# A change to a kernel

A Trainium2 kernel in raw Bass. Each change is traced through the code before it is run; then its result is given, and at the end why.

## The inputs

From the reference program:

~~~python
kernel_name = 'mk_prb_d1_jaxref_r8_9cd6d6'
~~~

The reference program's inputs, by name, type and shape:

~~~text
L0_attn_x: float32 [32, 256, 128]
L0_attn_W_x: float32 [256, 128]
L0_attn_b_x: float32 [256]
L0_attn_W_g: float32 [256, 128]
L0_attn_b_g: float32 [256]
L0_attn_conv_w: float32 [256, 1, 3]
L0_attn_conv_b: float32 [256]
L0_attn_A_raw: float32 [256, 16]
L0_attn_B_ssm: float32 [256, 16]
L0_attn_C_ssm: float32 [256, 16]
L0_attn_W_dt: float32 [256, 128]
L0_attn_b_dt: float32 [256]
L0_attn_W_out: float32 [128, 256]
L0_attn_b_out: float32 [128]
L0_attn_ln_g: float32 [128]
L0_attn_ln_b: float32 [128]
L0_ffn_W1: float32 [8, 128, 512]
L0_ffn_b1: float32 [8, 512]
L0_ffn_W2: float32 [8, 512, 128]
L0_ffn_b2: float32 [8, 128]
~~~

## The kernel

This version passes the check below. Parts that the changes do not touch are left out, as marked.

~~~python
from contextlib import ExitStack
import concourse.bass as bass
from concourse import mybir
ALU = mybir.AluOpType
ACT = mybir.ActivationFunctionType
AX_X = mybir.AxisListType.X
F32 = mybir.dt.float32
F32R = mybir.dt.float32r
BF16 = mybir.dt.bfloat16
I32 = mybir.dt.int32
U32 = mybir.dt.uint32
P = 128
Q = 32
NQ = P // Q
FT = 256
EPS = 1e-5
SOFT = 20.0
DT_MIN, DT_MAX = 0.001, 2.0
ROUND = 12582912.0
def ssm_moe_layer(nc, x, W_x, b_x, W_g, b_g, conv_w, conv_b, A_raw, B_ssm, C_ssm, W_dt, b_dt,
                  W_out, b_out, ln_g, ln_b, W1, b1, W2, b2, out):
    B, L, D = x.shape
    H, S = A_raw.shape
    E, _, DFF = W1.shape
    assert D == P and H % P == 0 and DFF % P == 0 and L % P == 0
    NTOK = B * L
    NT = NTOK // P
    HB = H // P
    KB = DFF // P
    NC = L // Q
    BC = B * NC
    CH = 512
    NCH = NTOK // CH
    TPC = CH // P
    NG = P // NQ
    NPAIR = HB * NG // 2
    PPB = NG // 2
    MAXT = (NTOK + E * (FT - 1)) // FT
    ROWS = (MAXT + 3) * FT
    PIECES = [0, NT // 8, NT // 2, NT]
    QT = len(PIECES) - 1
    NACT = [6, 12, 23]
    XT8 = NT // 8
    GB = 4
    NGATE = B // GB
    FH = FT // P
    CUT = [0, 4, 6, 8, 10, 12, 14, 16]
    NF = len(CUT) - 1
    NYP = 8
    NLOW = 3
    with ExitStack() as ctx:
        def sb(name, shape, dt=F32):
            return ctx.enter_context(nc.sbuf_tensor(name, shape, dt))
        def sem(name):
            return ctx.enter_context(nc.semaphore(name))
        xs_dram = nc.dram_tensor("sorted_tokens", [ROWS, D], F32).ap()
        ys_dram = nc.dram_tensor("sorted_outputs", [ROWS, D], F32).ap()
        xn_dram = nc.dram_tensor("normalised_tokens", [NTOK, D], F32).ap()
        RA = sb("RA", [P, NTOK])
        RB = sb("RB", [P, HB, NTOK])
        RC = sb("RC", [P, HB, NTOK])
        XN = RA[:, :].rearrange("p (t d) -> p t d", d=D)
        UT = [RA[:, :].rearrange("p (g c) -> p g c", g=NG), RC[:, 0, :].rearrange("p (g c) -> p g c", g=NG)]
        YT = [RC[:, 1, :], RA[:, :]]
        INTRA = RB[:, 0, 0:NTOK // 2].rearrange("p (g m) -> p g m", m=2 * Q)
        NGRP = HB * NG
        INJ = RB[:, 1, 0:NGRP * NQ * S].rearrange("p (g m) -> p g m", m=NQ * S)
        READ = RB[:, 1, NGRP * NQ * S:NGRP * NQ * S + NPAIR * P].rearrange("p (r m) -> p r m", m=P)
        RR = sb("RR", [P, 7 * CH], F32R)
        NSLOT = 4
# ... lines 71 to 73 left out
        needr = sb("needr", [1, MAXT + 3], I32)
        xh = [RR[:, s * CH:(s + 1) * CH] for s in range(2)]
        xl = [RR[:, (2 + s) * CH:(3 + s) * CH] for s in range(2)]
        PW = RR[:, 4 * CH:4 * CH + 2 * 3 * HB * P].rearrange("p (v j m) -> p v j m", v=2, m=P)
        W1h = [RR[:, o * DFF:(o + 1) * DFF] for o in (0, 1, 4)]
        W1l = [RR[:, o * DFF:(o + 1) * DFF] for o in (2, 3, 5)]
        XT = sb("XT", [P, 2 * FT], F32R)
        XTX = sb("XTX", [P, 4 * FT])
        XTF, XSIN = XTX[:, 0:2 * FT], XTX[:, 2 * FT:4 * FT]
        NTT = MAXT + 3
        TEXP = 25
        assert TEXP < NTOK // FT
        AR = sb("AR", [P, 11 * CH])
        ZERO = AR[:, 0:2 * CH]
        mb = [AR[:, (2 + s) * CH:(3 + s) * CH] for s in range(2)]
        eb = [AR[:, (4 + s) * CH:(5 + s) * CH] for s in range(2)]
        junk = AR[:, 6 * CH:7 * CH]
        W2S = [AR[:, s * DFF:(s + 1) * DFF].rearrange("p (k d) -> p k d", k=KB) for s in range(3)]
        RAWX = sb("RAWX", [P, DFF])
        W1RAW = [AR[:, 3 * CH:4 * CH], AR[:, 9 * CH:10 * CH], AR[:, 10 * CH:11 * CH], RAWX[:, :]]
        def raw_slot(k):
            return k + 1 if k < 2 else 0 if k % 2 == 0 else 3
        def raw_loads(k):
            return sum(raw_slot(j) == raw_slot(k) for j in range(k + 1))
        HID = [AR[:, (4 + 2 * n) * CH:(6 + 2 * n) * CH].rearrange("p (k t) -> p k t", k=KB) for n in range(2)]
        YSB = AR[:, 8 * CH:9 * CH]
        TG = AR[:, 9 * CH:11 * CH]
        identity = sb("identity", [P, P])
        vrows = sb("vrows", [8 + E * KB, P])
        VC = sb("VC", [P, 8 + E * KB])
# ... lines 104 to 125 left out
        acc1 = sb("acc1", [P, HB, NCH])
        acc2 = sb("acc2", [P, HB, NCH])
        sumx = sb("sumx", [P, NCH])
        sumt = sb("sumt", [P, 1])
        dtv = sb("dtv", [P, HB, 2])
        mean = sb("mean", [P, NT])
        rstd = sb("rstd", [P, NT])
# ... lines 133 to 136 left out
        epst, softc, c15, rnd = (consts[:, n:n + 1] for n in range(4))
        cmask = sb("cmask", [P, B * NC], BF16)
        A32 = sb("A32", [P, NPAIR])
        AP2 = sb("AP2", [P, 2, NPAIR])
        half4 = sb("half4", [P, 2, NQ])
        half = sb("half", [P, 2])
        jv = sb("jv", [P, Q + 1])
        jr = sb("jr", [P, Q])
        VG = (1, 3, 11, 12, 13, 15)
        def scaled(g):
            by_v = sum(v <= g for v in VG)
            return g + 1 - by_v, by_v
        wmean = sb("wmean", [P, HB + 1])
        fs = [[sb(f"fs{n}_{k}", [P, 16]) for n in range(5)] for k in range(3)]
        o = [0]
        def carve(region, n, dt=F32):
            a = region[:, o[0]:o[0] + n]
            o[0] += n
            return a if dt == F32 else a.bitcast(dt)
        RC1 = RC[:, 1, :]
        WRAW = carve(RC1, (3 * HB + HB) * D).rearrange("p (j d) -> p j d", d=D)
        WT = carve(RC1, 3 * HB * P)
        WOP = carve(RC1, HB * P).rearrange("p (b h) -> p b h", b=HB)
        ST = carve(RC1, NT * 6).rearrange("p (t k) -> p t k", k=6)
# ... lines 161 to 163 left out
        OH = carve(RC1, E * NT // 2, BF16)
        PI = carve(RC1, E * NT)
        PA = carve(RC1, E * NT)
        ONE = carve(RC1, E * NT)
        NUL = carve(RC1, P // 2, BF16)
        ONEB = carve(RC1, P // 2, BF16)
# ... lines 170 to 175 left out
        EX = carve(RC1, NS2).rearrange("p (b s j) -> p b s j", b=HB, s=S)
        ER = carve(RC1, HB * S * Q).rearrange("p (b s j) -> p b s j", b=HB, s=S)
        KP = carve(RC1, HB * (2 * Q - 1)).rearrange("p (b j) -> p b j", b=HB)
        TA = carve(RC1, HB * (Q + 1) * Q)
        TB = carve(RC1, HB * (Q + 1) * Q)
        D0 = [AR[:, 0:2 * BC], RAWX[:, :]]
        SX = [AR[:, 2 * (n + 1) * BC:2 * (n + 2) * BC] for n in range(2)]
        NDUO = NPAIR // 2
        DPB = PPB // 2
        TB8 = 8
        NB8 = NT // TB8
        TC = TB8 * D
        def batch(region, k):
            return region[:, k * TC:(k + 1) * TC].rearrange("p (t d) -> p t d", d=D)
        NAR = NB8 // 2
        GA = [batch(AR[:, 3 * CH:], n) for n in range(NAR)] + [batch(RB[:, 0, NTOK // 2:], n) for n in range(NB8 - NAR)]
        TH = NTOK // 4
        VV = [batch(RB[:, 1, o4:], k) for o4 in (0, 2 * TH, TH, 3 * TH) for k in range(2)]
        assert NB8 == 8 and NG * P == NTOK // 2 and NG * NQ * S == NTOK // 4 and PPB * P == NTOK // 4
        PS = ctx.enter_context(nc.psum_tensor("PS", [P, 8, 512], F32))
        ps = [PS[:, n, :] for n in range(8)]
        XB = [batch(RC[:, 1, :], NB8 - NAR + n) for n in range(NAR - 1)] + [batch(XTX[:, :], 0)] + [batch(RB[:, 0, :], n) for n in range(NB8 - NAR)]
        def vpsum(t):
            return ps[(t // 4) % 8][:, (t % 4) * D:(t % 4 + 1) * D]
        def vv(t):
            return VV[t // TB8][:, t % TB8, :]
# ... lines 202 to 258 left out
        s_asp = sem("a_softplus_input")
        s_asq = sem("a_softplus_done")
        s_earg = sem("exponents_ready")
        s_eexp = sem("decays_ready")
        s_jv = sem("iotas_ready")
        s_mat = sem("matrices_ready")
        s_w1 = [sem(f"w1_loaded_{s}") for s in range(4)]
        s_w2 = [sem(f"w2_loaded_{s}") for s in range(3)]
        s_ws = sem("w1_split")
        s_b2 = sem("b2_pair_ready")
        s_xs = sem("sorted_tile_loaded")
        s_tt = sem("sorted_tile_transposed")
        s_xtr = sem("sorted_tile_in_place")
# ... lines 272 to 299 left out
        ZR = 2 * CH // D
        XSR = ROWS // P
        NZ = -(-XSR // ZR)
        YR = (ROWS - NTOK) // P
        NY = -(-YR // ZR)
# ... lines 305 to 314 left out
        NSMALL = len(small)
        def slot(i):
            return bass.ds((i & 1) * FT, FT)
        def tile_of(region, i):
            return region[:, slot(i)].rearrange("p (h d) -> p h d", h=FH)
        def gate_cols(n):
            return slice(n * GB * L, (n + 1) * GB * L)
        def expert_bounds(eng):
            eng.wait_ge(s_bnd, 1)
            return [0, *nc.values_load_multi_w_load_instructions(tsi[0:1, :], engines=(eng.engine,), min_val=1, max_val=MAXT)[1]]
        block = ctx.enter_context(nc.Block())
        @block.sync
        def _(sp):
# ... lines 328 to 333 left out
            for n in range(NZ):
                w = min(ZR, XSR - n * ZR) * D
                sp.dma_start(xs_z[:, n * ZR * D:n * ZR * D + w], ZERO[:, 0:w]).then_inc(s_fill, 16)
            for n in range(NY):
                w = min(ZR, YR - n * ZR) * D
                sp.dma_start(ys_dram[NTOK:ROWS, :].rearrange("(p r) d -> p (r d)", p=P)[:, n * ZR * D:n * ZR * D + w],
                             ZERO[:, 0:w]).then_inc(s_fily, 16)
            for k in range(2):
                sp.dma_start(W1RAW[raw_slot(k)], W1[k]).then_inc(s_w1[raw_slot(k)], 16)
            sp.wait_ge(s_nrm, QT)
            sp.wait_ge(s_nra, QT)
            def store_xn(c):
                if c >= 2:
                    sp.wait_ge(s_xt[c % 2], c // 2)
                sp.dma_start(xn_v[:, c * TPC:(c + 1) * TPC, :], XN[:, c * TPC:(c + 1) * TPC, :]).then_inc(s_xnd, 16)
            def load_w1(k):
                sp.dma_start(W1RAW[raw_slot(k)], W1[k % E]).then_inc(s_w1[raw_slot(k)], 16)
            def load_w2(k):
                sp.dma_start(W2S[k % 3], W2[k % E].rearrange("(k p) d -> p k d", p=P)).then_inc(s_w2[k % 3], 16)
                sp.dma_start(b2s[:, k % 3, :], b2[k % E:k % E + 1, :].broadcast_to([P, D])).then_inc(s_w2[k % 3], 16)
            for c in range(6):
                store_xn(c)
# ... lines 356 to 361 left out
            def wait_rows(i):
                sp.wait_ge(s_ready, sp.value_load(needr[0:1, i], min_val=1, max_val=NT))
            def load_tile(t):
                for q in range(NQ):
                    part = xs_v[q][t] if isinstance(t, int) else xs_v[q][bass.ds(t, 1)].rearrange("o b k a -> b (o k) a")
                    sp.dma_start(XSIN[Q * q:Q * q + Q, slot(t)].rearrange("p (k a) -> p k a", a=Q), part).then_inc(s_xs, 16)
            wait_rows(slice(0, 1))
            load_tile(0)
            sp.wait_ge(s_fill, 16 * NZ)
            sp.wait_ge(s_fily, 16 * NY)
            for s in range(2):
                load_w2(s)
            wait_rows(slice(1, 2))
            sp.wait_ge(s_xs, 16 * NQ)
            load_tile(1)
            for c in range(12, NCH):
                store_xn(c)
            sp.wait_ge(s_tt, 1)
            wait_rows(slice(2, 3))
            sp.wait_ge(s_xs, 2 * 16 * NQ)
            load_tile(2)
            for hb in range(HB):
# ... lines 384 to 388 left out
            for g in range(E):
# ... lines 390 to 398 left out
                with sp.Fori(bounds[g], bounds[g + 1]) as i:
                    sp.wait_ge(s_xs, i * (16 * NQ) + 3 * 16 * NQ)
                    sp.sem_inc(s_step2, 1)
                    sp.wait_ge(s_tt, i + 2)
                    sp.sem_inc(s_step2, 1)
                    wait_rows(bass.ds(i + 3, 1))
                    sp.sem_inc(s_step2, 1)
                    load_tile(i + 3)
# ... lines 407 to 409 left out
                    sp.sem_inc(s_step2, 1)
                    sp.dma_start(ys_v[bass.ds(i, 1)].rearrange("o p h d -> p (o h) d"), tile_of(YSB, i)).then_inc(s_yst, 16)
            def load_x(n):
                sp.dma_start(XB[n], x_v[:, n * TB8:(n + 1) * TB8, :]).then_inc(s_xg[n], 16)
            def load_xn(n):
                sp.dma_start(VV[n], xn_v[:, n * TB8:(n + 1) * TB8, :]).then_inc(s_xr[n], 16)
            sp.wait_ge(s_xs, bounds[E] * (16 * NQ) + 3 * 16 * NQ)
            sp.sem_inc(s_step2, 1)
            sp.wait_ge(s_tt, bounds[E] + 3)
# ... lines 419 to 447 left out
        def _(pool):
            nc.gpsimd.memset(ZERO, 0.0).then_inc(s_zero, 1)
            nc.gpsimd.iota(jv[:, :], [[1, Q + 1]], base=0, channel_multiplier=0,
                           allow_small_or_imprecise_dtypes=True).then_inc(s_jv, 1)
            nc.gpsimd.iota(jr[:, :], [[-1, Q]], base=Q - 1, channel_multiplier=0,
                           allow_small_or_imprecise_dtypes=True).then_inc(s_jv, 1)
            nc.gpsimd.memset(identity[:, :], 0.0).then_inc(s_const, 1)
            nc.gpsimd.memset(NUL, 0.0).then_inc(s_const, 1)
            nc.gpsimd.memset(cmask[:, :], 1.0).then_inc(s_const, 1)
# ... lines 457 to 497 left out
            def low_part(i):
                pool.wait_ge(s_xtr, i + 1)
                nc.gpsimd.tensor_tensor(XT[:, FT:2 * FT], XTF[:, slot(i)], XT[:, 0:FT].bitcast(F32), ALU.subtract
                                        ).then_inc(s_xlo, 1)
# ... lines 502 to 546 left out
        def _(act):
# ... lines 548 to 553 left out
            def quarter(q):
                act.wait_ge(s_lnv, q + 1)
                c = slice(PIECES[q], PIECES[q + 1])
                nc.scalar.activation(lt[5][:, c], lt[1][:, c], ACT.Ln, bias=epst).then_inc(s_act, 1)
                act.wait_ge(s_act, q + 1)
                nc.scalar.activation(rstd[:, c], lt[5][:, c], ACT.Exp, scale=-0.5).then_inc(s_lny, 1)
            def high(s, i):
                act.wait_ge(s_xt[s], i + 1)
                if not isinstance(i, int) or i:
                    act.wait_ge(s_pr[2][HB - 1], i * 2 + (s - 1))
                nc.scalar.activation(xh[s], ps[s], ACT.Copy, accum_out=sumx[:, bass.ds(i * 2 + s, 1)]).then_inc(s_hi[s], 1)
            def normalise(q):
                act.wait_ge(s_nmr, q + 1)
                for t in range(PIECES[q + 1] - NACT[q], PIECES[q + 1]):
                    if t == NT - 12:
                        high(0, 0)
                        high(1, 0)
                    ins = nc.scalar.activation(XN[:, t, :], XN[:, t, :], ACT.Identity, scale=rstd[:, t:t + 1],
                                               bias=nmr[:, t:t + 1])
                ins.then_inc(s_nra, 1)
            def weights():
                act.wait_ge(s_wt, 4 * HB)
                PWH = PW[:, 0, :, :].rearrange("p j m -> p (j m)")
                for b, n in ((0, 4 * P), (1, 2 * P)):
                    w = slice(b * 4 * P, b * 4 * P + n)
                    nc.scalar.activation(WT[:, w], ps[b][:, 0:n], ACT.Copy).then_inc(s_wr, 1)
                    nc.scalar.activation(PWH[:, w], ps[b][:, 0:n], ACT.Copy).then_inc(s_wh, 1)
                nc.scalar.activation(WoT[:, :, :].rearrange("p b d -> p (b d)"), ps[3][:, 2 * P:4 * P], ACT.Copy).then_inc(s_wo, 1)
# ... lines 582 to 589 left out
            def gate_input(c):
                for hb in range(HB):
                    act.wait_ge(s_pr[2][hb], c + 1)
                    nc.scalar.activation(RC[:, hb, bass.ds(c * CH, CH)], ps[6 + hb], ACT.Identity,
                                         bias=bg[:, hb:hb + 1]).then_inc(s_ge[hb], 1)
            def softplus(c, blocks=range(HB)):
                for hb in blocks:
                    act.wait_ge(s_min[hb], c + 1)
                    nc.scalar.activation(eb[hb], mb[hb], ACT.Exp).then_inc(s_exp[hb], 1)
                    act.wait_ge(s_exp[hb], c + 1)
                    nc.scalar.activation(eb[hb], eb[hb], ACT.Ln, bias=1.0, accum_out=acc1[:, hb, bass.ds(c, 1)]
                                         ).then_inc(s_ln[hb], 1)
# ... lines 602 to 621 left out
            def high_weights(k):
                act.wait_ge(s_w1[raw_slot(k)], 16)
                nc.scalar.activation(W1h[k], W1RAW[raw_slot(k)], ACT.Copy).then_inc(s_wsh, 1)
            high_weights(0)
            act.wait_ge(s_tt, 1)
            nc.scalar.activation(XT[:, 0:FT], XTF[:, 0:FT], ACT.Copy).then_inc(s_xtr, 1)
            softplus(NCH - 1, [0])
            act.wait_ge(s_pr[2][HB - 1], NCH)
# ... lines 630 to 633 left out
            NPIECE = HB * NGATE
            RCF = RC[:, :, :].rearrange("p b t -> p (b t)")
            def gate_piece(n):
                z = RCF[:, bass.ds(n * (GB * L), GB * L)]
                nc.scalar.activation(z, z, ACT.Tanh, scale=0.5).then_inc(s_sig, 1)
            def place_tile(i):
                act.wait_ge(s_tt, i + 1)
                act.wait_ge(s_xlo, i)
                nc.scalar.activation(XT[:, 0:FT], XTF[:, slot(i)], ACT.Copy).then_inc(s_xtr, 1)
            for hb in range(HB):
                act.wait_ge(s_ge[hb], NCH)
                act.wait_ge(s_ln[hb], NCH)
            for g in range(E):
# ... lines 647 to 655 left out
                with act.Fori(bounds[g], bounds[g + 1]) as i:
                    for n in range(2):
                        e = (g + n) % E
                        for k in range(KB):
                            if k % 2 == 0:
                                act.wait_ge(s_m1[n], i * KB + (k + 2))
                            nc.scalar.activation(HID[n][:, k, :], ps[2 * n + k // 2][:, (k % 2) * FT:(k % 2 + 1) * FT],
                                                 ACT.Relu, bias=B1C[:, e, k:k + 1]).then_inc(s_re[n], 1)
                    place_tile(i + 1)
                    if g < 2:
                        with act.If(i < NPIECE):
                            gate_piece(nc.s_assert_within(i, 0, NPIECE - 1, skip_runtime_bounds_check_because="the If"))
                    with act.If(i == TEXP):
                        act.wait_ge(s_earg, 1)
                        nc.scalar.activation(EX, EX, ACT.Exp).then_inc(s_eexp, 1)
                        nc.scalar.activation(ER, ER, ACT.Exp).then_inc(s_eexp, 1)
                    act.wait_ge(s_m2, i + 1)
                    act.wait_ge(s_yst, i * 16 + 16)
                    for h in range(FH):
                        ins = nc.scalar.activation(YSB[:, bass.ds((i & 1) * FT + h * D, D)], ps[5 + h][:, 0:D], ACT.Copy, scale=0.5)
                    ins.then_inc(s_ysb, 1)
            def decay(q):
                if q >= 2:
                    act.wait_ge(s_scan, q - 1)
                for k in range(2):
                    r = 2 * q + k
                    nc.scalar.activation(D0[q % 2][:, k * BC:(k + 1) * BC], cmask[:, :], ACT.Identity,
                                         scale=A32[:, r:r + 1]).then_inc(s_d0, 1)
# ... lines 684 to 694 left out
            def scale_groups(k):
                act.wait_ge(s_fr, k + 1)
                for g in range(CUT[k], CUT[k + 1]):
                    if g in VG:
                        continue
                    for t in range(4 * g, 4 * g + 4):
                        j = t - 4 * CUT[k]
                        ins = nc.scalar.activation(vv(t), vpsum(t), ACT.Copy, scale=fs[k % 3][3][:, j:j + 1])
                    ins.then_inc(s_fn, 1)
# ... lines 704 to 721 left out
        def _(dve):
            count = [0]
            def link(ins):
                count[0] += 1
                ins.then_inc(s_dve, 1)
                dve.wait_ge(s_dve, count[0])
            V = nc.vector
# ... lines 729 to 739 left out
            def refine(v, y, a, b_):
                link(V.tensor_tensor(a, y, y, ALU.mult))
                link(V.tensor_tensor(b_, a, v, ALU.mult))
                link(V.tensor_scalar(a, b_, -0.5, 1.5, ALU.mult, ALU.add))
                link(V.tensor_tensor(y, y, a, ALU.mult))
            def variance(st, m, v, t1, t2):
                V.tensor_tensor(m, st[:, :, 1], st[:, :, 4], ALU.add)
                V.tensor_tensor(t1, st[:, :, 1], st[:, :, 4], ALU.subtract)
                link(V.tensor_tensor(v, st[:, :, 2], st[:, :, 5], ALU.add))
                link(V.scalar_tensor_tensor(t2, t1, 0.25, t1, ALU.mult, ALU.mult))
                V.tensor_scalar(m, m, 0.5, None, ALU.mult)
                link(V.scalar_tensor_tensor(t1, v, 1.0 / D, t2, ALU.mult, ALU.add))
# ... lines 752 to 768 left out
            def scales(q):
                c = slice(PIECES[q], PIECES[q + 1])
                link(V.tensor_tensor(xd[:, c, :], XN[:, c, 0:2], mean[:, c].rearrange("p (t o) -> p t o", o=1).broadcast_to(
                    [P, PIECES[q + 1] - PIECES[q], 2]), ALU.subtract))
                dve.wait_ge(s_lny, q + 1)
                y, a, b_ = rstd[:, c], lt[7][:, c], lt[8][:, c]
                link(V.tensor_tensor(a, y, y, ALU.mult))
                link(V.scalar_tensor_tensor(b_, lt[1][:, c], EPS, a, ALU.add, ALU.mult))
                link(V.tensor_scalar(a, b_, -0.5, 1.5, ALU.mult, ALU.add))
                link(V.tensor_tensor(y, y, a, ALU.mult))
                V.scalar_tensor_tensor(nmr[:, c], mean[:, c], -1.0, rstd[:, c], ALU.mult, ALU.mult).then_inc(s_nmr, 1)
# ... lines 780 to 799 left out
            def low(s, i):
                dve.wait_ge(s_hi[s], i + 1)
                V.tensor_tensor(xl[s], ps[s], xh[s].bitcast(F32), ALU.subtract).then_inc(s_lo[s], 1)
# ... lines 803 to 823 left out
            def clamp(c, hb):
                dve.wait_ge(s_pr[0][hb], c + 1)
                if not isinstance(c, int) or c:
                    dve.wait_ge(s_exp[hb], c)
                V.scalar_tensor_tensor(mb[hb], ps[2 + hb], bdt[:, hb:hb + 1], softc.broadcast_to([P, CH]), ALU.add, ALU.min,
                                       accum_out=acc2[:, hb, bass.ds(c, 1)]).then_inc(s_min[hb], 1)
            def split_low(k):
                dve.wait_ge(s_wsh, k + 1)
                V.tensor_tensor(W1l[k % 3], W1RAW[raw_slot(k)], W1h[k % 3].bitcast(F32), ALU.subtract).then_inc(s_ws, 1)
            def low_tile(i):
                dve.wait_ge(s_xtr, i + 1)
                V.tensor_tensor(XT[:, FT:2 * FT], XTF[:, slot(i)], XT[:, 0:FT].bitcast(F32), ALU.subtract
                                ).then_inc(s_xlo, 1)
            done = [0]
            def tiles_to(n):
                for i in range(done[0], min(n, NTT)):
                    dve.wait_ge(s_xs, 16 * NQ * (i + 1))
                    if i >= 2:
                        dve.wait_ge(s_xlo, i - 1)
                        dve.wait_ge(s_tt, i - 1)
                    V.transpose(XTF[:, slot(i)].rearrange("p (k b) -> p k b", b=Q),
                                XSIN[:, slot(i)].rearrange("p (k a) -> p k a", a=Q)).then_inc(s_tt, 1)
                    done[0] = i + 1
            def step(s, i, last=False):
# ... lines 848 to 851 left out
                if last:
                    dve.wait_ge(s_hi[0], NCH // 2)
                    dve.wait_ge(s_hi[1], NCH // 2)
                    V.tensor_reduce(sumt[:, :], sumx[:, :], AX_X, ALU.add).then_inc(s_sumx, 1)
                    split_low(0)
                    low_tile(0)
# ... lines 858 to 887 left out
            for i in range(1, NCH // 2 - 1):
                step(0, i)
                step(1, i)
            tiles_to(2)
            step(0, NCH // 2 - 1)
            step(1, NCH // 2 - 1, last=True)
            split_low(1)
            tiles_to(3)
            bounds = expert_bounds(dve)
            for hb in range(HB):
                dve.wait_ge(s_ue[hb], NCH)
            dve.wait_ge(s_ws, 2)
            def ahead(j):
                return (10 * j + 67) // 21
            def split_weights(k):
                dve.wait_ge(s_w1[raw_slot(k)], 16 * raw_loads(k))
                V.tensor_copy(W1h[k % 3], W1RAW[raw_slot(k)]).then_inc(s_wsh, 1)
                split_low(k)
            for hb in range(HB):
                for n in range(NGATE):
                    c = gate_cols(n)
                    u, z = RB[:, hb, c], RC[:, hb, c]
                    u3 = u.rearrange("p (b l) -> p b l", l=L)
                    t3 = TG.rearrange("p (b l) -> p b l", l=L)
# ... lines 912 to 927 left out
                    link(V.tensor_tensor(z, u, TG, ALU.add))
                    tiles_to(ahead(third + 2) if third else 5)
                    if hb == 0 and n == 0:
                        dve.wait_ge(s_ready, NT)
# ... lines 932 to 935 left out
                    link(V.transpose(UT[hb][:, :, n * w:(n + 1) * w].rearrange("p g c -> p c g"),
                                     z.rearrange("p (c i) -> p c i", i=Q)))
                    tiles_to(ahead(third + 3))
            for hb in range(HB):
                dve.wait_ge(s_min[hb], NCH)
                dve.wait_ge(s_ln[hb], NCH)
            dve.wait_ge(s_sumr, 1)
            V.tensor_reduce(dtv[:, :, 0], acc1[:, :, :], AX_X, ALU.add)
            link(V.tensor_reduce(dtv[:, :, 1], acc2[:, :, :], AX_X, ALU.add))
            link(V.tensor_tensor(dtv[:, :, 1], bdtm[:, :], dtv[:, :, 1], ALU.subtract))
            link(V.tensor_tensor(dtv[:, :, 0], dtv[:, :, 0], dtv[:, :, 1], ALU.add))
            link(V.tensor_scalar(dtv[:, :, 0], dtv[:, :, 0], 1.0 / NTOK, DT_MIN, ALU.mult, ALU.max))
            link(V.tensor_scalar(dtv[:, :, 0], dtv[:, :, 0], DT_MAX, None, ALU.min))
            dve.wait_ge(s_asq, 2)
            link(V.tensor_tensor(Aneg[:, :, :], sv[:, :, :], sv2[:, :, :], ALU.add))
            link(V.tensor_scalar(Aneg[:, :, :], Aneg[:, :, :], -1.0, None, ALU.mult))
            for hb in range(HB):
                link(V.tensor_scalar(aval[:, hb, :], Aneg[:, hb, :], dtv[:, hb, 0:1], None, ALU.mult))
            dve.wait_ge(s_jv, 2)
            av = aval[:, :, :].rearrange("p b (s o) -> p b s o", o=1)
            for hb in range(HB):
                V.tensor_tensor(EX[:, hb], av[:, hb].broadcast_to([P, S, Q + 1]),
                                jv[:, :].rearrange("p (o j) -> p o j", o=1).broadcast_to([P, S, Q + 1]), ALU.mult)
                ins = V.tensor_tensor(ER[:, hb], av[:, hb].broadcast_to([P, S, Q]),
                                      jr[:, :].rearrange("p (o j) -> p o j", o=1).broadcast_to([P, S, Q]), ALU.mult)
            ins.then_inc(s_earg, 1)
            tiles_to(27)
            for n in range(3 * NTOK // 2 // CH):
                hb, c = (0, n * CH) if n < NCH // 2 else (1, n * CH - NTOK // 2)
                V.memset(RB[:, hb, c:c + CH], 0.0)
                if n in (11, 23):
                    tiles_to(28 + n // 12)
            V.memset(KP.rearrange("p b j -> p (b j)"), 0.0)
            dve.wait_ge(s_const, 6)
            dve.wait_ge(s_wo, 1)
            V.tensor_reduce(wmean[:, 0:HB], WoT[:, :, :], AX_X, ALU.add)
            link(V.tensor_reduce(wmean[:, HB:HB + 1], bo[:, :], AX_X, ALU.add))
            for b in range(HB):
                V.scalar_tensor_tensor(WoT[:, b, :], wmean[:, b:b + 1].broadcast_to([P, D]), -1.0 / D, WoT[:, b, :],
                                       ALU.mult, ALU.add)
            link(V.scalar_tensor_tensor(bo[:, :], wmean[:, HB:HB + 1].broadcast_to([P, D]), -1.0 / D, bo[:, :],
                                        ALU.mult, ALU.add))
            link(V.tensor_copy(bop[:, :], bo[:, :]))
            link(V.tensor_tensor(bor[:, :], bo[:, :], bop[:, :], ALU.subtract))
            V.tensor_copy(bop[Q:2 * Q, :], bor[Q:2 * Q, :])
            link(V.tensor_copy(bop[2 * Q:, :], bor[2 * Q:, :]))
            link(V.tensor_tensor(bor[2 * Q:, :], bor[2 * Q:, :], bop[2 * Q:, :], ALU.subtract))
            link(V.tensor_copy(bop[2 * Q:, :], bor[2 * Q:, :]))
            link(V.tensor_reduce(half4[:, :, :], identity[:, :].rearrange("p (q h s) -> p h q s", q=NQ, h=2), AX_X, ALU.add))
            link(V.tensor_reduce(half[:, :], half4[:, :, :], AX_X, ALU.add))
            tiles_to(30)
            dve.wait_ge(s_eexp, 1)
            V.tensor_scalar(sv[:, :, :], EX[:, :, :, 1], -1.0, None, ALU.add)
            link(V.tensor_scalar(sv2[:, :, :], Aneg[:, :, :], 1e-6, None, ALU.add))
            link(V.reciprocal(sv2[:, :, :], sv2[:, :, :]))
            link(V.tensor_tensor(sv[:, :, :], sv[:, :, :], sv2[:, :, :], ALU.mult))
            link(V.tensor_tensor(sv[:, :, :], sv[:, :, :], Bssm[:, :, :], ALU.mult))
            link(V.tensor_tensor(sv2[:, :, :], sv[:, :, :], Cssm[:, :, :], ALU.mult))
            KT = TA[:, 0:HB * Q * S].rearrange("p (b j s) -> p b j s", b=HB, s=S)
            for hb in range(HB):
                ins = V.tensor_tensor(KT[:, hb], EX[:, hb, :, 0:Q].rearrange("p s j -> p j s"),
                                      sv2[:, hb, :].rearrange("p (o s) -> p o s", o=1).broadcast_to([P, Q, S]), ALU.mult)
            link(ins)
            for hb in range(HB):
                ins = V.tensor_reduce(KP[:, hb, Q - 1:2 * Q - 1], KT[:, hb], AX_X, ALU.add)
            link(ins)
            TO = TA[:, 0:HB * Q * Q].rearrange("p (b i j) -> p b i j", b=HB, j=Q)
            TT = TB[:, 0:HB * Q * Q].rearrange("p (b g i) -> p b g i", b=HB, i=Q)
            tiles_to(31)
            for j in range(Q):
                ins = V.tensor_copy(TO[:, :, :, j], KP[:, :, Q - 1 - j:2 * Q - 1 - j])
            link(ins)
            tiles_to(32)
            link(V.transpose(TB[:, 0:HB * Q * Q].rearrange("p (b g i) -> p b i g", b=HB, i=Q), TO))
            IN5 = INTRA.rearrange("p (b g) (w i) -> p b g w i", b=HB, i=Q)
            for q in range(NQ):
                r = slice(Q * q, Q * q + Q)
                for hb in range(HB):
                    ins = V.tensor_copy(IN5[r, hb, :, q % 2, :], TT[r, hb])
                if q % 2:
                    tiles_to(32 + q // 2)
            link(ins)
            IE = TA[:, 0:HB * S * Q].rearrange("p (b s j) -> p b s j", b=HB, s=S)
            IT = TB[:, 0:HB * S * Q].rearrange("p (b g s) -> p b g s", b=HB, s=S)
            dve.wait_ge(s_eexp, 2)
            for hb in range(HB):
                ins = V.tensor_tensor(IE[:, hb], ER[:, hb],
                                      sv[:, hb, :].rearrange("p (s o) -> p s o", o=1).broadcast_to([P, S, Q]), ALU.mult)
            link(ins)
            link(V.transpose(TB[:, 0:HB * S * Q].rearrange("p (b g s) -> p b s g", b=HB, s=S), IE))
            INJ5 = INJ.rearrange("p (b g) (q s) -> p b g q s", b=HB, q=NQ)
            for q in range(NQ):
                r = slice(Q * q, Q * q + Q)
                for hb in range(HB):
                    ins = V.tensor_copy(INJ5[r, hb, :, q, :], IT[r, hb])
            link(ins)
            tiles_to(34)
            RD = TA.rearrange("p (b i x) -> p b i x", b=HB, x=Q)
            for hb in range(HB):
                for rep in range(Q // S):
                    V.tensor_tensor(RD[:, hb, 0:Q, rep * S:(rep + 1) * S],
                                    EX[:, hb, :, 1:Q + 1].rearrange("p s j -> p j s"),
                                    Cssm[:, hb, :].rearrange("p (o s) -> p o s", o=1).broadcast_to([P, Q, S]), ALU.mult)
                    ins = V.tensor_copy(RD[:, hb, Q, rep * S:(rep + 1) * S], EX[:, hb, :, Q])
            link(ins)
            tiles_to(35)
            for hb in range(HB):
                ins = V.transpose(TB.rearrange("p (b g i) -> p b i g", b=HB, i=Q + 1)[:, hb],
                                  RD[:, hb])
            link(ins)
            RT = TB.rearrange("p (r a i) -> p a r i", a=2, i=Q + 1)
            for ab in range(2):
                for q in range(NQ):
                    src = slice(Q * q, Q * (q + 1))
                    dst = slice(Q * (2 * (q // 2) + ab), Q * (2 * (q // 2) + ab + 1))
                    m = Q * (2 * ab + q % 2)
                    V.tensor_scalar(READ[dst, :, m:m + Q], RT[src, ab, :, 0:Q], half[src, q % 2:q % 2 + 1], None, ALU.mult)
                    ins = V.tensor_scalar(AP2[dst, q % 2, :], RT[src, ab, :, Q], half[src, q % 2:q % 2 + 1], None, ALU.mult)
                if ab == 0:
                    tiles_to(36)
            link(ins)
            link(V.tensor_tensor(A32[:, :], AP2[:, 0, :], AP2[:, 1, :], ALU.add))
            tiles_to(MAXT)
            dve.wait_ge(s_re[0], bounds[E] * KB)
            for n in range(2):
# ... lines 1061 to 1063 left out
            def y_piece(hb, n):
                if n == 0:
                    dve.wait_ge(s_yev, (hb + 1) * PPB)
                if hb == 0 and NB8 - NAR <= n < NB8 - 1:
                    dve.wait_ge(s_xb, n - (NB8 - NAR) + 1)
                w = BC // NYP
                V.transpose(YT[hb][:, n * w * Q:(n + 1) * w * Q].rearrange("p (c i) -> p c i", i=Q),
                            UT[hb][:, :, n * w:(n + 1) * w].rearrange("p g c -> p c g")).then_inc(s_ytr, 1)
            def add_x(n):
                dve.wait_ge(s_gat[n], 16 * TB8)
                dve.wait_ge(s_xg[n], 16)
                V.tensor_tensor(GA[n], GA[n], XB[n], ALU.add).then_inc(s_xb, 1)
            XQ = (DPB - 3, DPB + 1, DPB + 4)
# ... lines 1077 to 1092 left out
            def scale_batch(k):
                w = 4 * (CUT[k + 1] - CUT[k])
                sq, a, _, y, b_ = (f[:, 0:w] for f in fs[k % 3])
                dve.wait_ge(s_fy, k + 1)
                link(V.tensor_tensor(a, y, y, ALU.mult))
                link(V.scalar_tensor_tensor(b_, sq, EPS * D, a, ALU.add, ALU.mult))
                link(V.scalar_tensor_tensor(a, b_, -0.5 / D, c15.broadcast_to([P, w]), ALU.mult, ALU.add))
                V.tensor_tensor(y, y, a, ALU.mult).then_inc(s_fr, 1)
            def scale_gain(g):
                k = max(j for j in range(NF) if CUT[j] <= g)
                dve.wait_ge(s_fr, k + 1)
                for t in range(4 * g, 4 * g + 4):
                    j = t - 4 * CUT[k]
                    ins = V.scalar_tensor_tensor(vv(t), vpsum(t), fs[k % 3][3][:, j:j + 1], lng[:, :], ALU.mult, ALU.mult)
                ins.then_inc(s_fp, 1)
            def by_scalar(n):
                return [g for g in (2 * n, 2 * n + 1) if g not in VG]
            def gain(n):
                w = 4 * len(by_scalar(n))
                dve.wait_ge(s_fn, scaled(by_scalar(n)[-1])[0])
                part = VV[n][:, 0:w, :]
                V.tensor_tensor(part, part, lng[:, :].rearrange("p (o d) -> p o d", o=1).broadcast_to([P, w, D]), ALU.mult
                                ).then_inc(s_fg, 1)
            def add_base(n):
                dve.wait_ge(s_fg, sum(len(by_scalar(m)) > 0 for m in range(n + 1)))
                dve.wait_ge(s_fp, scaled(2 * n + 1)[1])
                dve.wait_ge(s_xb, n + 1)
                V.tensor_tensor(VV[n], VV[n], GA[n], ALU.add).then_inc(s_fo, 1)
# ... lines 1121 to 1168 left out
        def _(pe):
            T = nc.tensor
            pe.wait_ge(s_const, 6)
            pe.wait_ge(s_wraw, 64)
            for n in range(4 * HB):
# ... lines 1174 to 1176 left out
                src = WRAW[:, n, :] if n < 3 * HB else WOP[:, n - 3 * HB, :]
                T.transpose(ps[bank][:, (n % 4) * P:(n % 4 + 1) * P], src, identity[:, :]).then_inc(s_wt, 1)
            pe.wait_ge(s_small, 16 * NSMALL)
            R = 8 + E * KB
            T.transpose(ps[2][:, 0:R], vrows[:, :], identity[0:R, 0:R]).then_inc(s_vt, 1)
            def transpose_chunk(s, i):
                t0 = (i * 2 + s) * TPC
                q = sum(t0 >= b for b in PIECES[1:])
                pe.wait_ge(s_nrm, q + 1)
                pe.wait_ge(s_nra, q + 1)
                if i:
                    pe.wait_ge(s_lo[s], i)
                for t in range(TPC):
                    ins = T.transpose(ps[s][:, t * P:(t + 1) * P], XN[:, t0 + t, :], identity[:, :])
                ins.then_inc(s_xt[s], 1)
# ... lines 1192 to 1197 left out
            def project(s, i, parts=range(3)):
                c = i * 2 + s
                pe.wait_ge(s_lo[s], i + 1)
                for j in parts:
                    free = (s_min, s_ue, s_ge)[j]
                    for hb in range(HB):
                        if not isinstance(c, int) or c:
                            pe.wait_ge(free[hb], c)
                        n, bank = j * HB + hb, ps[2 + 2 * j + hb]
                        T.matmul(bank, PW[:, 0, n, :], xh[s], start=True, stop=False)
                        T.matmul(bank, PW[:, 0, n, :], xl[s], start=False, stop=False)
                        T.matmul(bank, PW[:, 1, n, :], xh[s], start=False, stop=True).then_inc(s_pr[j][hb], 1)
# ... lines 1210 to 1235 left out
            for g in range(E):
# ... lines 1237 to 1240 left out
                with pe.Fori(bounds[g], bounds[g + 1]) as i:
                    pe.wait_ge(s_xlo, i + 1)
                    for n in range(2):
# ... lines 1244 to 1248 left out
                        for k in range(KB):
# ... lines 1250 to 1252 left out
                            T.matmul(bank, W1h[slot][:, w], XT[:, FT:2 * FT], start=False, stop=False)
                            T.matmul(bank, W1l[slot][:, w], XT[:, 0:FT], start=False, stop=True).then_inc(s_m1[n], 1)
                    if g == 0:
                        pe.wait_ge(s_ue[1], NCH)
# ... lines 1257 to 1283 left out
            def out_bank(r, w):
                return ps[2 + 2 * (r % 3) + w][:, 0:BC]
# ... lines 1286 to 1311 left out
            def first_half(n):
                pe.wait_ge(s_ytr, n * NYP // (NT // 4) + 1)
                pe.wait_ge(s_xr[n // 2], 16)
                if n >= 8:
                    pe.wait_ge(s_fn, scaled(n - 8)[0])
                    pe.wait_ge(s_fp, scaled(n - 8)[1])
                T.matmul(ps[n % 8].rearrange("p (t d) -> p t d", d=D), first[:, :],
                         bop[:, :].rearrange("p (o d) -> p o d", o=1).broadcast_to([P, 4, D]), start=True, stop=False)
                T.matmul(ps[n % 8], identity[:, :], VV[n // 2][:, 4 * (n % 2):4 * (n % 2) + 4, :].rearrange("p t d -> p (t d)"),
                         start=False, stop=False)
                for t in range(4 * n, 4 * n + 4):
                    T.matmul(vpsum(t), YT[0][:, t * P:(t + 1) * P], WoT[:, 0, :], start=False, stop=False)
            def second_half(n):
                pe.wait_ge(s_ytr, NYP + n * NYP // (NT // 4) + 1)
                for t in range(4 * n, 4 * n + 4):
                    ins = T.matmul(vpsum(t), YT[1][:, t * P:(t + 1) * P], WoT[:, 1, :], start=False, stop=(t % 4 == 3))
                ins.then_inc(s_po, 1)
# ... lines 1329 to 1335 left out
_INS = ['x', 'W_x', 'b_x', 'W_g', 'b_g', 'conv_w', 'conv_b', 'A_raw', 'B_ssm', 'C_ssm', 'W_dt', 'b_dt', 'W_out', 'b_out',
        'ln_g', 'ln_b']
_INS = ['L0_attn_' + n for n in _INS] + ['L0_ffn_' + n for n in ('W1', 'b1', 'W2', 'b2')]
_OUTS = [((32, 256, 128), 'float32')]
def kernel(**inputs):
# ... lines 1341 to 1346 left out
    for name in _INS:
        a = _np.ascontiguousarray(inputs[name])
        arrays[f"in_{name}_dram"] = a
        args.append(nc.dram_tensor(f"in_{name}_dram", a.shape, _mybir.dt.from_np(a.dtype), kind="ExternalInput").ap())
    for i, (shape, dtype) in enumerate(_OUTS):
        dt = _mybir.dt.from_np(_np.dtype(dtype))
        args.append(nc.dram_tensor(f"out_{i}_dram", shape, dt, kind="ExternalOutput").ap())
# ... lines 1354 to 1358 left out
~~~

## The check

Each version is built for the chip and then run in the instruction-level simulator with its race detector on. The run must end, and the outputs must be finite and agree with the reference within bounds. A version can fail by a data race, a semaphore race, a deadlock, NaN or inf, wrong values, a read of memory that it has not written, or a refusal by the build. The simulator fills memory that was never written with NaN and refuses most reads of bytes that still belong to an earlier tile. The race detector takes semaphore waits and drains, with what follows from them, as order. Queue order serves between TensorE's matmuls and transposes, except in the row-tile case below; on another engine it does not order a compute instruction's write after an earlier compute instruction's read, whatever the distance. It also counts as data races, when nothing orders them, two engines on one PSUM bank and 32-partition quadrant, reads included; two matmuls from different row tiles of one tiling mode into one bank and quadrant; and two Pool instructions in which different Q7 cores both read or both write the same 16 partitions, the cores being counted from each operand's start partition. A wait on an engine's compute instruction covers its earlier compute instructions. Most reads of SBUF or PSUM bytes last written under another tensor's name are refused, padding included.

## Change 1, to the kernel above

~~~diff
--- before.py
+++ after.py
@@ -55,6 +55,7 @@
             return ctx.enter_context(nc.semaphore(name))
         xs_dram = nc.dram_tensor("sorted_tokens", [ROWS, D], F32).ap()
         ys_dram = nc.dram_tensor("sorted_outputs", [ROWS, D], F32).ap()
+        zero_dram = nc.dram_tensor("zero_row", [1, NTOK // 2], F32).ap()
         xn_dram = nc.dram_tensor("normalised_tokens", [NTOK, D], F32).ap()
         RA = sb("RA", [P, NTOK])
         RB = sb("RB", [P, HB, NTOK])
@@ -81,8 +82,9 @@
         XTX = sb("XTX", [P, 4 * FT])
         XTF, XSIN = XTX[:, 0:2 * FT], XTX[:, 2 * FT:4 * FT]
         NTT = MAXT + 3
-        TEXP = 25
-        assert TEXP < NTOK // FT
+        TEXP = 28
+        TZERO = 29
+        assert TEXP < TZERO < NTOK // FT
         AR = sb("AR", [P, 11 * CH])
         ZERO = AR[:, 0:2 * CH]
         mb = [AR[:, (2 + s) * CH:(3 + s) * CH] for s in range(2)]
@@ -140,6 +142,8 @@
         AP2 = sb("AP2", [P, 2, NPAIR])
         half4 = sb("half4", [P, 2, NQ])
         half = sb("half", [P, 2])
+        quad = sb("quad", [P, NQ])
+        odd = sb("odd", [P, 2])
         jv = sb("jv", [P, Q + 1])
         jr = sb("jr", [P, Q])
         VG = (1, 3, 11, 12, 13, 15)
@@ -262,6 +266,9 @@
         s_eexp = sem("decays_ready")
         s_jv = sem("iotas_ready")
         s_mat = sem("matrices_ready")
+        s_zrow = sem("zero_row_stored")
+        s_gdone = sem("gates_done")
+        s_rzero = sem("reading_matrix_cleared")
         s_w1 = [sem(f"w1_loaded_{s}") for s in range(4)]
         s_w2 = [sem(f"w2_loaded_{s}") for s in range(3)]
         s_ws = sem("w1_split")
@@ -338,6 +345,7 @@
                 w = min(ZR, YR - n * ZR) * D
                 sp.dma_start(ys_dram[NTOK:ROWS, :].rearrange("(p r) d -> p (r d)", p=P)[:, n * ZR * D:n * ZR * D + w],
                              ZERO[:, 0:w]).then_inc(s_fily, 16)
+            sp.dma_start(zero_dram.rearrange("o (r c) -> (o r) c", c=2 * CH), ZERO[0:NTOK // (4 * CH), :]).then_inc(s_zrow, 16)
             for k in range(2):
                 sp.dma_start(W1RAW[raw_slot(k)], W1[k]).then_inc(s_w1[raw_slot(k)], 16)
             sp.wait_ge(s_nrm, QT)
@@ -669,6 +677,10 @@
                         act.wait_ge(s_earg, 1)
                         nc.scalar.activation(EX, EX, ACT.Exp).then_inc(s_eexp, 1)
                         nc.scalar.activation(ER, ER, ACT.Exp).then_inc(s_eexp, 1)
+                    with act.If(i == TZERO):
+                        act.wait_ge(s_gdone, 1)
+                        act.wait_ge(s_zrow, 16)
+                        act.dma_start(RB[:, 1, NTOK // 2:NTOK], zero_dram.broadcast_to([P, NTOK // 2])).then_inc(s_rzero, 16)
                     act.wait_ge(s_m2, i + 1)
                     act.wait_ge(s_yst, i * 16 + 16)
                     for h in range(FH):
@@ -898,7 +910,7 @@
                 dve.wait_ge(s_ue[hb], NCH)
             dve.wait_ge(s_ws, 2)
             def ahead(j):
-                return (10 * j + 67) // 21
+                return (10 * j + 64) // 20
             def split_weights(k):
                 dve.wait_ge(s_w1[raw_slot(k)], 16 * raw_loads(k))
                 V.tensor_copy(W1h[k % 3], W1RAW[raw_slot(k)]).then_inc(s_wsh, 1)
@@ -940,7 +952,7 @@
                 dve.wait_ge(s_min[hb], NCH)
                 dve.wait_ge(s_ln[hb], NCH)
             dve.wait_ge(s_sumr, 1)
-            V.tensor_reduce(dtv[:, :, 0], acc1[:, :, :], AX_X, ALU.add)
+            V.tensor_reduce(dtv[:, :, 0], acc1[:, :, :], AX_X, ALU.add).then_inc(s_gdone, 1)
             link(V.tensor_reduce(dtv[:, :, 1], acc2[:, :, :], AX_X, ALU.add))
             link(V.tensor_tensor(dtv[:, :, 1], bdtm[:, :], dtv[:, :, 1], ALU.subtract))
             link(V.tensor_tensor(dtv[:, :, 0], dtv[:, :, 0], dtv[:, :, 1], ALU.add))
@@ -959,12 +971,7 @@
                 ins = V.tensor_tensor(ER[:, hb], av[:, hb].broadcast_to([P, S, Q]),
                                       jr[:, :].rearrange("p (o j) -> p o j", o=1).broadcast_to([P, S, Q]), ALU.mult)
             ins.then_inc(s_earg, 1)
-            tiles_to(27)
-            for n in range(3 * NTOK // 2 // CH):
-                hb, c = (0, n * CH) if n < NCH // 2 else (1, n * CH - NTOK // 2)
-                V.memset(RB[:, hb, c:c + CH], 0.0)
-                if n in (11, 23):
-                    tiles_to(28 + n // 12)
+            tiles_to(28)
             V.memset(KP.rearrange("p b j -> p (b j)"), 0.0)
             dve.wait_ge(s_const, 6)
             dve.wait_ge(s_wo, 1)
@@ -983,7 +990,9 @@
             link(V.tensor_copy(bop[2 * Q:, :], bor[2 * Q:, :]))
             link(V.tensor_reduce(half4[:, :, :], identity[:, :].rearrange("p (q h s) -> p h q s", q=NQ, h=2), AX_X, ALU.add))
             link(V.tensor_reduce(half[:, :], half4[:, :, :], AX_X, ALU.add))
-            tiles_to(30)
+            link(V.tensor_reduce(quad[:, :], identity[:, :].rearrange("p (q i) -> p q i", q=NQ), AX_X, ALU.add))
+            link(V.tensor_tensor(odd[:, :], quad[:, 0:2], quad[:, 2:4], ALU.add))
+            tiles_to(29)
             dve.wait_ge(s_eexp, 1)
             V.tensor_scalar(sv[:, :, :], EX[:, :, :, 1], -1.0, None, ALU.add)
             link(V.tensor_scalar(sv2[:, :, :], Aneg[:, :, :], 1e-6, None, ALU.add))
@@ -1001,20 +1010,15 @@
             link(ins)
             TO = TA[:, 0:HB * Q * Q].rearrange("p (b i j) -> p b i j", b=HB, j=Q)
             TT = TB[:, 0:HB * Q * Q].rearrange("p (b g i) -> p b g i", b=HB, i=Q)
+            tiles_to(30)
+            lag0 = KP[:, :, Q - 1:Q]
+            link(V.tensor_copy(TO, bass.AP(lag0.tensor, lag0.offset, [lag0.ap[0], lag0.ap[1], (1, Q), (-1, Q)])))
+            link(V.transpose(TB[:, 0:HB * Q * Q].rearrange("p (b g i) -> p b i g", b=HB, i=Q), TO))
             tiles_to(31)
-            for j in range(Q):
-                ins = V.tensor_copy(TO[:, :, :, j], KP[:, :, Q - 1 - j:2 * Q - 1 - j])
-            link(ins)
-            tiles_to(32)
-            link(V.transpose(TB[:, 0:HB * Q * Q].rearrange("p (b g i) -> p b i g", b=HB, i=Q), TO))
             IN5 = INTRA.rearrange("p (b g) (w i) -> p b g w i", b=HB, i=Q)
-            for q in range(NQ):
-                r = slice(Q * q, Q * q + Q)
+            for w in range(2):
                 for hb in range(HB):
-                    ins = V.tensor_copy(IN5[r, hb, :, q % 2, :], TT[r, hb])
-                if q % 2:
-                    tiles_to(32 + q // 2)
-            link(ins)
+                    V.tensor_scalar(IN5[:, hb, :, w, :], TT[:, hb], odd[:, w:w + 1], None, ALU.mult)
             IE = TA[:, 0:HB * S * Q].rearrange("p (b s j) -> p b s j", b=HB, s=S)
             IT = TB[:, 0:HB * S * Q].rearrange("p (b g s) -> p b g s", b=HB, s=S)
             dve.wait_ge(s_eexp, 2)
@@ -1022,14 +1026,15 @@
                 ins = V.tensor_tensor(IE[:, hb], ER[:, hb],
                                       sv[:, hb, :].rearrange("p (s o) -> p s o", o=1).broadcast_to([P, S, Q]), ALU.mult)
             link(ins)
-            link(V.transpose(TB[:, 0:HB * S * Q].rearrange("p (b g s) -> p b s g", b=HB, s=S), IE))
+            tiles_to(32)
+            link(V.transpose(IT.rearrange("p b g s -> p b s g"), IE))
             INJ5 = INJ.rearrange("p (b g) (q s) -> p b g q s", b=HB, q=NQ)
             for q in range(NQ):
-                r = slice(Q * q, Q * q + Q)
                 for hb in range(HB):
-                    ins = V.tensor_copy(INJ5[r, hb, :, q, :], IT[r, hb])
+                    ins = V.tensor_scalar(INJ5[:, hb, :, q, :], IT[:, hb], quad[:, q:q + 1], None, ALU.mult)
+                if q == 1:
+                    tiles_to(33)
             link(ins)
-            tiles_to(34)
             RD = TA.rearrange("p (b i x) -> p b i x", b=HB, x=Q)
             for hb in range(HB):
                 for rep in range(Q // S):
@@ -1038,11 +1043,13 @@
                                     Cssm[:, hb, :].rearrange("p (o s) -> p o s", o=1).broadcast_to([P, Q, S]), ALU.mult)
                     ins = V.tensor_copy(RD[:, hb, Q, rep * S:(rep + 1) * S], EX[:, hb, :, Q])
             link(ins)
-            tiles_to(35)
+            tiles_to(34)
             for hb in range(HB):
                 ins = V.transpose(TB.rearrange("p (b g i) -> p b i g", b=HB, i=Q + 1)[:, hb],
                                   RD[:, hb])
             link(ins)
+            tiles_to(35)
+            dve.wait_ge(s_rzero, 16)
             RT = TB.rearrange("p (r a i) -> p a r i", a=2, i=Q + 1)
             for ab in range(2):
                 for q in range(NQ):
~~~

### Trace

1. Hunks in order.
 - `zero_dram`: new DRAM row, [1, 4096].
 - `TEXP` 25 to 28; new `TZERO = 29`.
 - New SBUF tensors `quad` [P, 4] and `odd` [P, 2].
 - Semaphores `s_zrow`, `s_gdone`, `s_rzero`.
 - SP: one added DMA from `ZERO[0:4, :]` to `zero_dram`.
 - ACT loop: at `i == TZERO`, a broadcast DMA into `RB[:, 1, 4096:8192]`.
 - DVE `ahead` retimed; `s_gdone` on the `acc1` reduce; 24 memsets of RB removed; `quad`/`odd` computed.
 - DVE `tiles_to` counts lowered; TO built by one hand-made access pattern; INTRA and INJ written by masked `tensor_scalar` on all partitions; `s_rzero` waited before READ is written.

2. Sizes. NTOK = 8192, NT = 64, FT = 256, HB = 2, NG = 32, NPAIR = 32. The assertion `NG * NQ * S == NTOK // 4` gives S = 16. INTRA is `RB[:, 0, 0:4096]`, INJ is `RB[:, 1, 0:4096]`, READ is `RB[:, 1, 4096:8192]`. The added SBUF is 24 bytes per partition before padding, so no total is formed.

3. The zero row source. `zero_dram.rearrange("o (r c) -> (o r) c", c=1024)` is [4, 1024], and `ZERO[0:4, :]` is [4, 1024]. The shapes agree, and ZERO was already read by the preceding fill DMAs in the same stream, after its memset. The values are zeros.

4. Who overwrites ZERO, and does that writer wait for the new read? `ZERO = AR[:, 0:2 * CH]` is AR columns 0 to 1023. `W2S[0]` and `W2S[1]` start at columns 0 and DFF; DFF = 512, because the W1 raw slots of width CH receive rows of DFF. SP runs:
 `sp.wait_ge(s_fill, 16 * NZ)`, `sp.wait_ge(s_fily, 16 * NY)`, then `load_w2(0)`, `load_w2(1)`.
 Those waits cover the NZ fills and NY fills. The new DMA increments `s_zrow`, not either of them, and is issued after the last `s_fily` DMA. The only wait on `s_zrow` is `act.wait_ge(s_zrow, 16)` in ACT iteration 29, far later, and the diff adds no other. Since the semaphore is new, unchanged omitted lines cannot wait on it.

5. Could another order cover it? Both DMAs are issued by SP. The Trainium skill's DMA page says completion is not FIFO per issuing engine, and that a DMA is spread over k engines chosen from its own shape. The zero-row DMA has a slowest dimension of 4 rows, so it uses k = 4; earlier fills at k = 16 prove nothing about it. A later DMA completing on the same ring would show its reads finished. Between the new DMA and `load_w2(0)` SP's printed waits are `s_nrm`, `s_nra`, `s_xt`, the row readiness, `s_fill` and `s_fily`. None is raised by the zero-row DMA. The read of partitions 0 to 3, columns 0 to 1023, against the W2 write is unordered: a data race.

6. The other end of the DRAM row. ACT waits `s_zrow` to 16 before reading `zero_dram`, so that RAW is ordered. Destination [128, 4096] matches the broadcast; a source may repeat. `s_gdone` comes after the linked gate operations `link(V.tensor_tensor(z, u, TG, ALU.add))`, so DVE's reads of RB half 1 are complete. DVE then waits `s_rzero` at 16 before writing READ. This part is ordered.

7. Full coverage without memsets. IN5 is written for w = 0, 1 and hb = 0, 1 over all partitions, all of INTRA. INJ5 is written for q = 0..3 and both hb, all of INJ. `quad[p, q]` is the sum of identity columns of quadrant q, so 1 only for p in quadrant q. `odd[:, w]` is quad w plus quad w+2, matching the former `q % 2`. Identity is covered by `s_const` at 6. TT and IT are finite wherever the old copies used them, every quadrant included, so the zero products stay zero.

8. The hand-made pattern. `lag0` starts at KP index 31 of each block; dims (1, 32), (-1, 32) give index 31 + i - j, from 0 to 62, inside the 63 entries. The old loop had TO[i, j] = KP[31 - j + i]. Equal, with the partition step kept from `lag0.ap[0]`.

9. Removed `link(ins)` after IN5. The IN5 reads of TB precede `link(ins)` of the IE products on DVE, and that wait covers earlier DVE instructions before the transpose into TB. INJ is linked as before.

10. The retimed tiles: does ACT iteration 28 get what it needs? In the loop `place_tile(i + 1)` comes before `with act.If(i == TEXP)`. At i = 28 it waits `s_tt` >= 30. `s_tt` rises once per tile in `tiles_to`, so 30 needs `tiles_to(30)`.
 DVE, after `s_earg`, runs `tiles_to(28)`, `tiles_to(29)`, then `dve.wait_ge(s_eexp, 1)`; `tiles_to(30)` follows it. `s_eexp` is raised only inside the If of iteration 28.

11. Had the gate phase already gone past 29? The last printed call of each gate piece uses `ahead(third + 3)`. The definition of `third` is omitted; counting three per gate piece over 16 pieces gives a last `third` of 45, so (480 + 64) // 20 = 27. That agrees with `tiles_to(28)` next. So s_tt = 29 when DVE blocks, ACT needs 30, and neither proceeds. In the old version `place_tile(26)` needed 27 and DVE reached 30 before its wait, so the cycle is new. All 32 or more tiles are run, so iteration 28 is always reached.

12. The zeroing at iteration 29 would itself be safe: `s_gdone` is early, and DVE waits for `s_rzero` only after `tiles_to(35)`. Transposing tile 34 needs `s_xlo` at 33, past iteration 29 on ACT, which needs nothing from READ.

13. Weighing. Two faults stand: the unordered reuse of ZERO by `load_w2(0)`, and the cycle between `s_tt` at 30 and `s_eexp`. Both follow on every schedule. `load_w2` is issued by SP before the expert loop, while the cycle closes only at trip 28. The race is therefore met first; a deadlock is the alternative if the detector credits SP's queue order here. The forecast is a data race on AR columns 0 to 1023.

Verdict before the run: it fails with a data race (chance of passing: 3 in 100).

### Result

The version deadlocked.

~~~text
DeadlockException: Deadlock detected!
simulate(): machine quiescent with 50 timeline(s) still parked — deadlock:
  core 0 I-2019: parked on SemWait { wait: SyncWait { sync_type: semaphore, id: 207, ant_name: Some("sorted_tile_in_place"), wait_mode: sem_ge_reg, wait_value: None, wait_reg: Some("Pool_tmp_2014") }, receive_overhead_ns: 8 }
  core 0 I-3355: parked on SemWait { wait: SyncWait { sync_type: semaphore, id: 206, ant_name: Some("sorted_tile_transposed"), wait_mode: sem_ge_reg, wait_value: None, wait_reg: Some("Activation_tmp_3351") }, receive_overhead_ns: 4 }
  core 0 I-4654: parked on SemWait { wait: SyncWait { sync_type: semaphore, id: 190, ant_name: Some("decays_ready"), wait_mode: sem_ge_imm, wait_value: Some(1), wait_reg: None }, receive_overhead_ns: 7 }
[cut]
~~~

## Trying a fix

Steps 10 and 11 found it: `decays_ready` at 1 is the vector wait `s_eexp`, `sorted_tile_transposed` the scalar wait 30, `sorted_tile_in_place` the Pool follower. The message is cut. Tile 29 must be transposed before that wait. Steps 4 and 5 also hold, so `load_w2` gets a wait on `s_zrow`.

~~~diff
--- before.py
+++ after.py
@@ -378,4 +378,5 @@
             sp.wait_ge(s_fill, 16 * NZ)
             sp.wait_ge(s_fily, 16 * NY)
+            sp.wait_ge(s_zrow, 16)
             for s in range(2):
                 load_w2(s)
@@ -993,5 +994,5 @@
             link(V.tensor_reduce(quad[:, :], identity[:, :].rearrange("p (q i) -> p q i", q=NQ), AX_X, ALU.add))
             link(V.tensor_tensor(odd[:, :], quad[:, 0:2], quad[:, 2:4], ALU.add))
-            tiles_to(29)
+            tiles_to(30)
             dve.wait_ge(s_eexp, 1)
             V.tensor_scalar(sv[:, :, :], EX[:, :, :, 1], -1.0, None, ALU.add)
~~~

Tile 29 needs `s_xlo` and `s_tt` at 28, which scalar trip 26 supplies, so `s_tt` reaches 30 before the vector engine blocks and `place_tile(29)` passes. The later `tiles_to(30)` adds nothing. `s_zrow` rises to 16 once, so the added wait ends and counts every increment. The risk is a second fault behind the deadlock: the zero DMA into RB, or a tile count resting on left-out lines. Both look sound, so a pass is likelier. Chance of passing: 82 in 100.

The patched version passed the check.

The run confirms that the two edits together pass; no run tested `sp.wait_ge(s_zrow, 16)` alone, and the patched version was not run on a chip. Moving `tiles_to(30)` ahead of the `s_eexp` wait cures the cycle and keeps both trips. It gives up the tile that the change had left until after the wait. Setting `TEXP` one trip earlier, at 27, would by the same count also do. "Both look sound" rested partly on left-out lines. Scalar trip 26 supplies neither count itself: its `place_tile(27)` lets `s_xlo` be raised to 28 by the low part of tile 27, and `s_tt` at 28 comes from the vector engine's own transposes.

## Why change 1 failed

The deciding rule is semaphore arithmetic in the code: the count that a trip demands before its signal must be supplied before the supplier blocks on that signal. Before the change `TEXP = 25` needed 27 and DVE ran `tiles_to(30)` first, three tiles to spare. A chip would hang as well, since these are unsatisfiable waits, which the Trainium skill's page on debugging hangs lists as a cause.

The trace in hindsight. Steps 10 and 11 derived this deadlock with the right numbers. Step 13 went wrong: "The race is therefore met first" rested on calling both faults certain. The cycle alone closes by arithmetic on every schedule.

Step 5 was weaker. It looked for a wait raised by the zero-row DMA itself and did not follow what `s_xt`, `wait_rows` and the later DMAs imply. Within one ring a later packet's write comes after an earlier packet's read, so a later DMA that covers the same rings, once waited for, can show those reads finished; harm on a chip was not settled. The message names no race; whether the checker would report one with the cycle gone and no wait was not run. The first try took the race as holding, which no run shows. The patched version's `sp.wait_ge(s_zrow, 16)` before `load_w2` orders that reuse of `ZERO` outright.

To carry over. When a change moves a loop trip that another engine waits for, compare the count needed by every wait before the signal in that trip with the count the waiter has supplied before it blocks. A cycle that closes by arithmetic outranks a race resting on an unfinished search for order.
